# A change to a kernel

A Trainium2 kernel in raw Bass. Each change is traced through the code before it is run; then its result is given, and at the end why.

## The inputs

The reference program's inputs, by name, type and shape:

~~~text
L0_attn_hidden_states: float32 [4, 1024, 256]
L0_attn_Wq: float32 [256, 256]
L0_attn_Wk: float32 [256, 128]
L0_attn_Wv: float32 [256, 128]
L0_attn_Wo: float32 [256, 256]
L0_ffn_w1: float32 [1024, 256]
L0_ffn_b1: float32 [1024]
L0_ffn_w2: float32 [256, 1024]
L0_ffn_b2: float32 [256]
~~~

## The kernel

This version passes the check below. Parts that the changes do not touch are left out, as marked.

~~~python
from contextlib import ExitStack
import concourse.bass as bass
from concourse import mybir
F32 = mybir.dt.float32
F32R = mybir.dt.float32r
BF16 = mybir.dt.bfloat16
I32 = mybir.dt.int32
ALU = mybir.AluOpType
ACT = mybir.ActivationFunctionType
AX_X = mybir.AxisListType.X
RMAX = bass.bass_isa.ReduceOp.max
P = 128
WIN = 128
# ... lines 14 to 20 stand in the diff
TC = CH // P
def kernel_program(nc, x, Wq, Wk, Wv, Wo, w1, b1, w2, b2, out):
    B, S, D = x.shape
    F = w1.shape[0]
    T = S // P
    NC = S // CH
    KD = D // P
    FT = F // P
    H, HD = 16, D // 16
    KVH = Wk.shape[1] // HD
    REP = H // KVH
    QT = H * HD // P
    HT = P // HD
    NQ = 4
# ... lines 35 to 37 left out
    KROWS = NPART * HD
    SHIFT_ROWS = 3
    KEEPN = max(1, int(KEEP * S))
    VW = HD + 1
    assert (KD, QT, NC, T, KVH * HD) == (2, 2, 2, 8, P)
    STEPS = [(c, g, kb) for c in range(NC) for g in range(H // NQ) for kb in range(TC * (c + 1))]
    NSTEP = len(STEPS)
    NG = NC * H // NQ
    GROUP_END = [max(i for i, (c, g, _) in enumerate(STEPS) if c * (H // NQ) + g == n) for n in range(NG)]
    C1 = GROUP_END[H // NQ - 1] + 1
# ... lines 48 to 51 left out
        c, _, kb = STEPS[i]
        return TC * c <= kb + 1 < TC * (c + 1)
    def spans(i):
        c, _, kb = STEPS[i]
        lo = P * max(0, kb - TC * c)
        return lo, min(CH, max(lo, P * (kb + 2 - TC * c)))
    with ExitStack() as ctx:
        def sb(name, shape, dt=F32):
            return ctx.enter_context(nc.sbuf_tensor(name, shape, dt))
        def sem(name):
            s = ctx.enter_context(nc.semaphore(name))
            sems.append(s)
            return s
        sems = []
        ident = sb("ident", [P, P])
        ones = sb("ones", [P, P])
        before = sb("before", [P, P], BF16)
        after = sb("after", [P, P], BF16)
# ... lines 70 to 77 left out
        b2_bc = sb("b2_bc", [P, D])
# ... lines 79 to 81 left out
        shift = sb("shift", [P, 1])
        exact_flag = sb("exact_flag", [P, 1], I32)
        xn = sb("xn", [P, T, D])
        xT_hi = sb("xT_hi", [P, KD, S], F32R)
        xT_lo = sb("xT_lo", [P, KD, S], F32R)
# ... lines 87 to 92 left out
        near_mask = sb("near_mask", [P, T, P], BF16)
        mask_ident = sb("mask_ident", [P, P], BF16)
        key_bias = sb("key_bias", [P, T])
        landmark = sb("landmark", [P, T])
# ... lines 97 to 104 stand in the diff
        attT = sb("attT", [P, QT, CH])
        den = sb("den", [P, P])
        rden = den
        rden_bc = sb("rden_bc", [P, QT, CH])
        resid = sb("resid", [P, CH])
        stats = sb("stats", [P, T, 6])
        mv = sb("mv", [P, T, 2])
        root_in = sb("root_in", [P, T + 1])
        root = sb("root", [P, T + 1])
        root_t = sb("root_t", [P, T + 1])
# ... lines 115 to 133 stand in the diff
        w_nat = scratch[:, 0:KD * NW].rearrange("p (k n) -> p k n", k=KD)
        wk_rep = scratch[:, KD * NW:KD * NW + KD * D].rearrange("p (k n) -> p k n", k=KD)
        gram = scratch[:, KD * (NW + D):KD * (NW + D) + D]
        sc_ps = ctx.enter_context(nc.psum_tensor("sc_ps", [P, 4, CH], F32))
        att_ps = ctx.enter_context(nc.psum_tensor("att_ps", [P, 2, CH], F32))
        aux_ps = ctx.enter_context(nc.psum_tensor("aux_ps", [P, 2, CH], F32))
        dve_chain, act_chain, pool_chain = sem("dve_chain"), sem("act_chain"), sem("pool_chain")
        w1_in, w2_in, wqkv_in, wo_in, b_in, x_in = (sem(n) for n in ("w1_in", "w2_in", "wqkv_in", "wo_in", "b_in", "x_in"))
        consts_done, wabs_done, wtotal_done, tern_done, wT_done = (
            sem(n) for n in ("consts_done", "wabs_done", "wtotal_done", "tern_done", "wT_done"))
        wnat_split, gram_done, gram_sum_done, bound_sum_done, bound_ps_done, bound_max_done, bound_root_done = (
            sem(n) for n in ("wnat_split", "gram_done", "gram_sum_done", "bound_sum_done", "bound_ps_done",
                             "bound_max_done", "bound_root_done"))
        aux_done = sem("aux_done")
# ... lines 148 to 163 stand in the diff
            def f(ins):
                counter[0] += 1
                ins.then_inc(chain, 1)
                eng.wait_ge(chain, counter[0])
            return f
        def clear_semaphores():
            with nc.Block(no_gpsimd_drain=True) as block:
                @block.sync
                def _(sp):
                    lo = min(s.num for s in sems)
                    assert [s.num for s in sems] == list(range(lo, lo + len(sems)))
                    sp.sem_clear(range(lo, lo + len(sems)))
        with nc.Block(no_gpsimd_drain=True) as block:
            @block.sync
            def _(sp):
                sp.dma_start(w1_nat, w1.rearrange("(t p) d -> p t d", p=P)).then_inc(w1_in, 16)
                sp.dma_start(w2_nat, w2.rearrange("(t p) f -> p t f", p=P)).then_inc(w2_in, 16)
                sp.dma_start(b1_sb[:, :], b1.rearrange("(t p) -> p t", p=P), allow_slow_non_contiguous=True).then_inc(b_in, 16)
                sp.dma_start(b2_bc[0:1, :], b2.rearrange("(a n) -> a n", a=1)).then_inc(b_in, 16)
                sp.wait_ge(b_in, 32)
                sp.wait_ge(x_in, 16)
            @block.scalar
            def _(act):
                act.dma_start(w_nat[:, :, 0:D], Wq.rearrange("(k p) n -> p k n", p=P)).then_inc(wqkv_in, 16)
                act.dma_start(w_nat[:, :, D:D + P], Wk.rearrange("(k p) n -> p k n", p=P)).then_inc(wqkv_in, 16)
                act.dma_start(w_nat[:, :, D + P:NW], Wv.rearrange("(k p) n -> p k n", p=P)).then_inc(wqkv_in, 16)
# ... lines 190 to 310 left out
        def row_maxima():
# ... lines 312 to 343 left out
            with nc.Fori(0, T) as t:
                with nc.Block(no_gpsimd_drain=True) as block:
# ... lines 346 to 357 left out
                    def _(dve):
# ... lines 359 to 363 left out
                        for h in range(H):
                            dve.wait_ge(sc_done, h + 1)
                            ps = sc_ps[:, 2 * (h % 2):2 * (h % 2) + 2, :].rearrange("p a n -> p (a n)")
                            dve.tensor_tensor(masked, ps, mask, ALU.add).then_inc(masked_done, 1)
                            dve.wait_ge(masked_done, h + 1)
                            lk(dve.tensor_reduce(row_max[:, h:h + 1], masked, AX_X, ALU.max))
                        dve.tensor_scalar(row_max, row_max, -1.0, None, ALU.mult).then_inc(max_done, 1)
# ... lines 371 to 374 left out
                        dve.tensor_tensor(parts[:, 2, :], left, parts[:, 1, :], ALU.subtract).then_inc(max_split, 1)
                    @block.scalar
                    def _(act):
                        act.wait_ge(max_row_done, 1)
                        act.activation(parts[:, 0, :], aux_ps[0:H, 0, 0:P], ACT.Copy).then_inc(aux_first, 1)
                    @block.sync
                    def _(sp):
                        sp.wait_ge(max_split, 1)
                        for r in range(SHIFT_ROWS):
                            sp.dma_start(q_stack[KROWS + r:KROWS + r + 1, :, bass.ds(t * P, P)],
# ... lines 385 to 415 stand in the diff
                return [(n,) + j[1:] for n, j in enumerate(jobs) if lo <= j[0] < hi]
            bank_of, used = [], [0, 0]
            for j in jobs:
                if j[1] == "ffn_down" and j[3]:
                    bank_of.append(bank_of[-1])
                    continue
                bank = sum(used) % 2
# ... lines 423 to 425 left out
            with nc.Block(no_gpsimd_drain=True) as block:
                @block.sync
                def _(sp):
                    def stack_q(c):
                        cs = slice(c * CH, (c + 1) * CH)
                        for i in range(NPART):
                            for m in range(QT):
                                sp.dma_start(q_stack[i * HD:(i + 1) * HD, m * HT:(m + 1) * HT, cs],
                                             q_parts[:, m, QPART[i], cs]).then_inc(stack_in[c], 16)
# ... lines 435 to 456 stand in the diff
                                sp.dma_start(rden_bc[:, m, s * P:(s + 1) * P],
                                             src.unsqueeze(1).to_broadcast([HT, HD, P])).then_inc(rden_in, 16)
# ... lines 459 to 491 stand in the diff
                def _(pe):
                    def job(n, kind, *a):
                        bank, before_it = bank_of[n]
                        ps = aux_ps[:, bank, :]
                        if before_it and not (kind == "ffn_down" and a[1]):
                            pe.wait_ge(aux_free[bank], before_it)
                        if kind == "ffn_up":
                            c, f, _ = a
                            for k in range(KD):
                                for part in (xT_hi, xT_lo):
                                    last = pe.matmul(ps, w1T[:, k, f * P:(f + 1) * P], part[:, k, c * CH:(c + 1) * CH],
                                                     start=(k == 0 and part is xT_hi), stop=(k == KD - 1 and part is xT_lo))
# ... lines 504 to 518 stand in the diff
                                                 start=(k == 0), stop=(k == KD - 1))
                        elif kind == "transpose":
                            k, c = a
                            pe.wait_ge(xn_done, TC * (c + 1))
                            for q in range(TC):
                                last = pe.transpose(ps[:, q * P:(q + 1) * P], xn[:, c * TC + q, k * P:(k + 1) * P], ident[:, :])
                        elif kind in ("k_proj", "q_proj"):
                            m, c = a if kind == "q_proj" else (QT, a[0])
                            pe.wait_ge(xT_done, KD * NC)
                            ws, xs = slice(m * P, (m + 1) * P), slice(c * CH, (c + 1) * CH)
                            mms = [(w, xp, k) for k in range(KD) for w, xp in ((wqkv_hi, xT_hi), (wqkv_hi, xT_lo), (wqkv_lo, xT_hi))]
                            for i, (w, xp, k) in enumerate(mms):
                                last = pe.matmul(ps, w[:, k, ws], xp[:, k, xs], start=(i == 0), stop=(i == len(mms) - 1))
                        elif kind == "v_proj":
                            for q in range(TC):
                                t = a[0] * TC + q
                                mms = [(xp, w, k) for k in range(KD) for xp, w in ((xT_hi, wqkv_hi), (xT_lo, wqkv_hi), (xT_hi, wqkv_lo))]
# ... lines 536 to 551 stand in the diff
                                t = a[0] * TC + q
                                last = pe.transpose(ps[:, q * P:(q + 1) * P], score[:, t:t + 1].to_broadcast([P, P]), ident[:, :])
                        elif kind == "dilate":
                            pe.wait_ge(lm_done, 1)
                            for i in range(3):
                                last = pe.matmul(ps[:, 0:T], band[:, i, :], lm_pad[:, i:i + T], start=(i == 0), stop=(i == 2))
                        last.then_inc(aux_done, 1)
                    def scores(i, u):
# ... lines 560 to 567 stand in the diff
                                pe.wait_ge(exp_done, 2 * (i - 1) + u + 1)
                            for hh in range(2):
                                h = g * NQ + 2 * u + hh
                                last = pe.matmul(sc_ps[:, 2 * u + hh, lo:CH], k_stack[0:KROWS + SHIFT_ROWS, h // REP, kb * P:(kb + 1) * P],
                                                 q_stack[0:KROWS + SHIFT_ROWS, h, c * CH + lo:(c + 1) * CH], start=True, stop=(near == lo))
                            if near > lo:
                                first = 0 if has_tri(i) else kb + 1
                                end = kb + 2 if has_local(i) else 1
                                for hh in range(2):
                                    last = pe.matmul(sc_ps[:, 2 * u + hh, lo:near], mask_ident[:, :], near_mask[:, first:end:kb + 1, :],
                                                     start=False, stop=True)
                            last.then_inc(sc_done, 1)
                    def values(i):
# ... lines 581 to 590 left out
                        last.then_inc(pv_done, 1)
# ... lines 592 to 611 left out
                def _(act):
                    def job(n, kind, *a):
                        bank, before_it = bank_of[n]
                        ps = aux_ps[:, bank, :]
                        if kind == "ffn_up":
# ... lines 617 to 623 stand in the diff
                            act.wait_ge(aux_done, n + 1)
                            act.activation(xT_hi[:, k, c * CH:(c + 1) * CH], ps, ACT.Copy).then_inc(aux_first, 1)
                        elif kind in ("k_proj", "q_proj"):
                            dst = k_parts[:, 0, a[0] * CH:(a[0] + 1) * CH] if kind == "k_proj" else \
                                q_parts[:, a[0], 0, a[1] * CH:(a[1] + 1) * CH]
                            act.wait_ge(aux_done, n + 1)
                            if main and kind == "q_proj":
                                act.wait_ge(stack_in[1], 16 * NPART * QT)
                            act.activation(dst, ps, ACT.Copy).then_inc(aux_first, 1)
                        elif kind == "v_proj":
                            act.wait_ge(aux_done, n + 1)
                            for q in range(TC):
                                t = a[0] * TC + q
                                last = act.activation(v_sb[:, t, 0:KVH * VW].rearrange("p (j w) -> p j w", w=VW)[:, :, 0:HD],
                                                      ps[:, q * P:(q + 1) * P].rearrange("p (j d) -> p j d", d=HD), ACT.Copy)
                            last.then_inc(aux_free[bank], 1)
                        elif kind == "score_row":
                            act.wait_ge(aux_done, n + 1)
# ... lines 642 to 656 stand in the diff
                            act.wait_ge(sc_done, 2 * i + u + 1)
                            us = slice(2 * u, 2 * u + 2)
                            if near > lo:
                                last = act.activation(probs[:, i % 3, us, lo:near], sc_ps[:, us, lo:near], ACT.Exp,
                                                      bias=shift[:, 0:1], scale=HD ** -0.5)
                            if near < CH:
                                last = act.activation(probs[:, i % 3, us, near:CH], sc_ps[:, us, near:CH], ACT.Exp,
                                                      bias=key_bias[:, kb:kb + 1], scale=HD ** -0.5)
                            last.then_inc(exp_done, 1)
# ... lines 666 to 671 stand in the diff
                            exps(i)
# ... lines 673 to 694 stand in the diff
                    def rsqrt(m):
                        v, y, t = root_in[:, 0:m], root[:, 0:m], root_t[:, 0:m]
                        lk(dve.tensor_scalar(y.bitcast(I32), v.bitcast(I32), -0.5, 1597463007.0, ALU.mult, ALU.add))
                        lk(dve.tensor_scalar(v, v, -0.5, None, ALU.mult))
                        for _ in range(3):
                            lk(dve.tensor_tensor(t, v, y, ALU.mult))
                            lk(dve.tensor_tensor(t, t, y, ALU.mult))
# ... lines 702 to 734 stand in the diff
                            m = c * KD + k
# ... lines 736 to 749 stand in the diff
                            part = [(k_parts[:, r, c * CH:(c + 1) * CH] if kind == "k_proj" else
                                     q_parts[:, a[0], r, c * CH:(c + 1) * CH]) for r in range(3)]
                            dve.wait_ge(aux_first, first + 1)
                            ins = dve.tensor_tensor(resid[:, :], ps, part[0], ALU.subtract)
                            ins.then_inc(aux_free[bank], 1)
                            dve.wait_ge(aux_free[bank], before_it + 1)
                            lk(dve.tensor_copy(part[1], resid[:, :]))
                            ins = dve.tensor_tensor(part[2], resid[:, :], part[1], ALU.subtract)
                            if kind == "q_proj":
                                ins.then_inc(q_split, 1)
# ... lines 760 to 780 stand in the diff
                                dve.wait_ge(x_in, 16)
                            lk(dve.bn_stats(stats[:, k, :], xn[:, k, :]))
                            lk(dve.bn_aggr(mv[:, k, :], stats[:, k, :]))
                        elif k == T:
                            lk(dve.tensor_scalar(root_in[:, 0:T], mv[:, :, 1], LN_EPS, None, ALU.add))
                            rsqrt(T)
                            lk(dve.tensor_copy(rstd[:, :], root[:, 0:T]))
                    def normalise_x(t):
                        dve.tensor_scalar(xn[:, t, :], xn[:, t, :], mv[:, t, 0:1], rstd[:, t:t + 1], ALU.subtract, ALU.mult).then_inc(xn_done, 1)
# ... lines 790 to 803 stand in the diff
                    def rank(t):
                        if t == 0:
                            dve.wait_ge(score_done, 1)
# ... lines 807 to 820 stand in the diff
                            dve.tensor_scalar(lm_pad[:, 1:T + 1], score_t[:, :], float(KEEPN), None, ALU.is_lt).then_inc(lm_done, 1)
                    def group_out(n):
                        dve.wait_ge(pv_done, GROUP_END[n] + 1)
# ... lines 824 to 837 stand in the diff
                        for k in range(T):
                            normalise_x(k)
                    for j in jobs_at(-9, 0):
                        job(*j)
                    for i in range(last_step + 1 if not main else NSTEP + LAG):
                        for j in jobs_at(i - 0.5, i):
                            job(*j)
                        for j in jobs_at(i, i + 0.5):
                            job(*j)
                        if main:
# ... lines 848 to 884 stand in the diff
    import numpy as _np
    import concourse.bacc as _bacc
    from concourse import mybir as _mybir
    from concourse.bass_utils import run_bass_kernel_spmd as _run
# ... lines 889 to 899 left out
~~~

## The check

Each version is built for the chip and then run in the instruction-level simulator with its race detector on. The run must end, and the outputs must be finite and agree with the reference within bounds. A version can fail by a data race, a semaphore race, a deadlock, NaN or inf, wrong values, a read of memory that it has not written, or a refusal by the build. The simulator fills memory that was never written with NaN and refuses most reads of bytes that still belong to an earlier tile.

## Change 1, to the kernel above

~~~diff
--- before.py
+++ after.py
@@ -14,7 +14,6 @@
 KEEP, ALPHA, HOPS = 0.33, 0.7, 2
 NEG = 10000.0
 LN_EPS, DIV_EPS = 1e-5, 1e-6
-EXP_MAX = 88.0
 MASK_UNIT = 200.0
 BOUND_MAX = 32.0
 CH = 512
@@ -97,8 +96,6 @@
         hid = sb("hid", [P, 2, CH])
         h_hi = sb("h_hi", [P, FT, CH], F32R)
         h_lo = sb("h_lo", [P, FT, CH], F32R)
-        zbuf = sb("zbuf", [P, D])
-        ebuf = sb("ebuf", [P, D])
         gate = sb("gate", [P, TC, D])
         prod = sb("prod", [P, D])
         att_raw = sb("att_raw", [P, CH])
@@ -115,19 +112,17 @@
         rstd = sb("rstd", [P, T])
         ssq = sb("ssq", [P, T + 1])
         norm = sb("norm", [P, T + 1])
-        colsum = sb("colsum", [P, KD, NC])
-        mean = sb("mean", [P, KD])
-        mean_sq = sb("mean_sq", [P, KD])
-        mean_hl = sb("mean_hl", [P, KD, 2], F32R)
-        dots = sb("dots", [P, 2 * T + 2])
+        dots = sb("dots", [P, T])
         score = sb("score", [P, T])
         score_t = sb("score_t", [P, T])
         count = sb("count", [P, T, 4])
         lm_pad = sb("lm_pad", [P, T + 2], BF16)
         score_row = rden_bc[:, :, :].rearrange("p a n -> p (a n)")
         junk = resid[:, :].bitcast(BF16)
+        mean_row = prod
         w1_nat = probs[:, 0].rearrange("p a n -> p (a n)").rearrange("p (t d) -> p t d", d=D)
         w2_nat = probs[:, 1].rearrange("p a n -> p (a n)").rearrange("p (t f) -> p t f", f=F)
+        x_prev = hid[:, :, :].rearrange("p a n -> p (a n)").rearrange("p (t d) -> p t d", d=D)
         head_block = hid[:, 0, 0:P]
         w_tmp = probs[:, 2].rearrange("p a n -> p (a n)")
         scratch = q_parts[:, :, :, :].rearrange("p a b n -> p (a b n)").bitcast(F32)
@@ -148,16 +143,16 @@
         aux_free = [sem("aux_free0"), sem("aux_free1")]
         aux_first = sem("aux_first")
         var_done, std_root, xn_done, xT_done = (sem(n) for n in ("var_done", "std_root", "xn_done", "xT_done"))
-        mean_done, norm_in, norm_root, score_done, row_done, lm_done = (
-            sem(n) for n in ("mean_done", "norm_in", "norm_root", "score_done", "row_done", "lm_done"))
+        dots_done, score_done, row_done, lm_done = (
+            sem(n) for n in ("dots_done", "score_done", "row_done", "lm_done"))
         stack_in = [sem("stack_in0"), sem("stack_in1")]
         kstack_in, q_split = sem("kstack_in"), sem("q_split")
-        commit_done, mask_done = sem("commit_done"), sem("mask_done")
         sc_done, exp_done, pv_done = (sem(n) for n in ("sc_done", "exp_done", "pv_done"))
         att_out, att_in, rden_done, rden_in, attT_done = (
             sem(n) for n in ("att_out", "att_in", "rden_done", "rden_in", "attT_done"))
-        hid_split, z_done, ez_done, prod_done, y_done, xres_in, y_out = (
-            sem(n) for n in ("hid_split", "z_done", "ez_done", "prod_done", "y_done", "xres_in", "y_out"))
+        hid_split, hi_done, hid_split_pool, z_done, gate_done, prod_done, y_done, xres_in, y_out = (
+            sem(n) for n in ("hid_split", "hi_done", "hid_split_pool", "z_done", "gate_done", "prod_done", "y_done", "xres_in", "y_out"))
+        xprev_in = sem("xprev_in")
         masked_done, max_done, max_row_done, max_split, max_in = (
             sem(n) for n in ("masked_done", "max_done", "max_row_done", "max_split", "max_in"))
         def link(eng, chain, counter):
@@ -385,31 +380,38 @@
                                          parts[:, r, :]).then_inc(max_in, 16)
                         sp.wait_ge(max_in, 16 * SHIFT_ROWS)
                 clear_semaphores()
-        def jobs_of(main, prep):
+        def jobs_of(main, prep, prev):
             jobs = []
+            n_prev = TC if prev else 0
+            if prev:
+                jobs += [(4 + t // 2, "out_proj", TC + t, t) for t in range(TC)]
             if main:
-                jobs += [(1 + 2 * (2 * t + half), "ffn_down", t, half) for t in range(TC) for half in range(2)]
+                jobs += [(at, "ffn_down", i // 2, i % 2) for i, at in enumerate(FFN_DOWN_AT)]
                 jobs += [(C1 - 0.5, "ffn_up", 1, f, f) for f in range(FT)]
-                jobs += [(C1 + at, "out_proj", t) for t, at in enumerate((11, 13, 15, 16))]
+                jobs += [(C1 + at, "out_proj", t, n_prev + t) for t, at in enumerate((11, 13, 15, 16))]
                 jobs += [(C1 + 18 + 2 * t + half, "ffn_down", TC + t, half) for t in range(TC) for half in range(2)]
-                jobs += [(NSTEP + 5, "out_proj", TC + t) for t in range(TC)]
+            if main and not prep:
+                jobs += [(NSTEP + 5, "out_proj", TC + t, n_prev + TC + t) for t in range(TC)]
             if prep:
                 s = C1 if main else 0
                 jobs += [(s + 1 + KD * c + k, "transpose", k, c) for c in range(NC) for k in range(KD)]
                 jobs += [(s + 5 + c, "k_proj", c) for c in range(NC)]
-                jobs += [(s + 7, "mean_dot")]
+                jobs += [(s + 5, "mean_row")]
                 jobs += [(s + at, "q_proj", m, c) for (m, c), at in zip(((0, 0), (1, 0), (0, 1), (1, 1)), (8, 10, 12, 14))]
                 jobs += [(s + 17, "score_row", i) for i in range(2)]
                 jobs += [(s + 28, "dilate")]
                 jobs += [(NSTEP + 3, "v_proj", i) for i in range(2)]
                 jobs += [(NSTEP + 4, "ffn_up", 0, f, f + (FT if main else 0)) for f in range(FT)]
             return sorted(jobs, key=lambda j: j[0])
+        FFN_DOWN_AT = (6, 7, 9, 10, 11, 12, 13, 14)
         RANK_AT = 19
-        def turn(b, main, prep, x_next):
+        LN_AT = 5
+        def turn(b, main, prep, prev, x_next):
             if main:
                 with nc.If(exact != 0):
                     row_maxima()
-            jobs = jobs_of(main, prep)
+            jobs = jobs_of(main, prep, prev)
+            n_prev = TC if prev else 0
             S0 = C1 if main else 0
             last_step = NSTEP + 5
             def jobs_at(lo, hi):
@@ -435,22 +437,18 @@
                     def stack_k():
                         for i in range(NPART):
                             sp.dma_start(k_stack[i * HD:(i + 1) * HD, :, :], k_parts[:, KPART[i], :]).then_inc(kstack_in, 16)
-                    if main:
-                        stack_q(1)
-                    if prep and main:
-                        sp.dma_start(xn[:, :, :], x_next.rearrange("(t p) d -> p t d", p=P)).then_inc(x_in, 16)
                     def att_group(n):
                         c, g = n // (H // NQ), n % (H // NQ)
                         sp.wait_ge(att_out, n + 1)
-                        if c == 1 and g == 0:
-                            sp.wait_ge(aux_done, 1 + max(i for i, j in enumerate(jobs) if j[1] == "out_proj" and j[2] < TC))
+                        if g == 0 and (c == 1 or prev):
+                            sp.wait_ge(aux_done, 1 + [i for i, j in enumerate(jobs) if j[1] == "out_proj"][n_prev - 1 + c * TC])
                         h = g * NQ
                         for q in range(NQ):
                             row = (h % HT + q) * HD
                             sp.dma_start(attT[row:row + HD, h // HT, :], att_raw[32 * q:32 * q + HD, :]).then_inc(att_in, 16)
                         sp.dma_start(den[h * TC:(h + NQ) * TC, :], att_raw[HD:P:32, :]).then_inc(att_in, 16)
-                    def spread_rden(c):
-                        sp.wait_ge(rden_done, c + 1)
+                    def spread_rden(turn_no):
+                        sp.wait_ge(rden_done, turn_no + 1)
                         for m in range(QT):
                             for s in range(TC):
                                 src = rden[m * HT * TC + s:(m + 1) * HT * TC:TC, :]
@@ -459,33 +457,50 @@
                     if main:
                         xb = x[b].rearrange("(t p) d -> p t d", p=P)
                         ob = out[b].rearrange("(t p) d -> p t d", p=P)
+                        if prev:
+                            xp = x[b - 1].rearrange("(t p) d -> p t d", p=P)
+                            op = out[b - 1].rearrange("(t p) d -> p t d", p=P)
+                            spread_rden(0)
+                            sp.dma_start(x_prev, xp[:, TC:T, :]).then_inc(xprev_in, 16)
+                        if prep:
+                            sp.dma_start(xn[:, :, :], x_next.rearrange("(t p) d -> p t d", p=P)).then_inc(x_in, 16)
+                        stack_q(1)
+                        if prev:
+                            sp.wait_ge(y_done, TC)
+                            sp.dma_start(op[:, TC:T, :], x_prev).then_inc(y_out, 16)
                         for n in range(4):
                             att_group(n)
-                        spread_rden(0)
+                        spread_rden(int(prev))
+                        x_end = TC if prep else T
                         if prep:
                             sp.wait_ge(aux_done, n_transposes[-1] + 1)
-                        sp.dma_start(xn[:, :, :], xb).then_inc(xres_in, 16)
+                            sp.wait_ge(dots_done, T)
+                        sp.dma_start(xn[:, 0:x_end, :], xb[:, 0:x_end, :]).then_inc(xres_in, 16)
                         att_group(4)
                         if prep:
                             sp.wait_ge(q_split, 2)
                             stack_q(0)
                         att_group(5)
-                        sp.wait_ge(y_done, TC)
+                        sp.wait_ge(y_done, n_prev + TC)
                         sp.dma_start(ob[:, 0:TC, :], xn[:, 0:TC, :]).then_inc(y_out, 16)
                         att_group(6)
                         if prep:
                             sp.wait_ge(sc_done, 2 * NSTEP)
                             stack_k()
                         att_group(7)
-                        spread_rden(1)
-                        sp.wait_ge(y_done, 2 * TC)
-                        sp.dma_start(ob[:, TC:T, :], xn[:, TC:T, :]).then_inc(y_out, 16)
-                        sp.wait_ge(y_out, 32)
+                        if prep:
+                            sp.wait_ge(att_in, 16 * (NQ + 1) * NG)
+                        else:
+                            spread_rden(prev + 1)
+                            sp.wait_ge(y_done, n_prev + 2 * TC)
+                            sp.dma_start(ob[:, TC:T, :], xn[:, TC:T, :]).then_inc(y_out, 16)
+                        sp.wait_ge(y_out, 16 * (prev + 1 + (not prep)))
                     else:
                         sp.wait_ge(q_split, QT * NC)
                         stack_k()
                         stack_q(0)
                     if prep:
+                        sp.wait_ge(hid_split_pool, (1 + main) * FT // 2)
                         sp.wait_ge(stack_in[0], 16 * NPART * QT)
                         sp.wait_ge(kstack_in, 16 * NPART)
                 @block.tensor
@@ -504,15 +519,16 @@
                         elif kind == "ffn_down":
                             t, half = a
                             if t >= TC:
-                                pe.wait_ge(hid_split, FT)
+                                pe.wait_ge(hid_split, FT // 2)
+                                pe.wait_ge(hid_split_pool, FT // 2)
                             q = t % TC
                             for f in range(half * FT // 2, (half + 1) * FT // 2):
                                 for part in (h_hi, h_lo):
                                     last = pe.matmul(ps[:, 0:D], part[:, f, q * P:(q + 1) * P], w2T[:, f, :],
                                                      start=(f == 0 and part is h_hi), stop=(f == FT - 1 and part is h_lo))
                         elif kind == "out_proj":
-                            t, = a
-                            pe.wait_ge(attT_done, t // TC + 1)
+                            t, u = a
+                            pe.wait_ge(attT_done, u // TC + 1)
                             q = t % TC
                             for k in range(KD):
                                 last = pe.matmul(ps[:, 0:D], attT[:, k, q * P:(q + 1) * P], wo_sb[:, k, :],
@@ -536,16 +552,9 @@
                                 for i, (xp, w, k) in enumerate(mms):
                                     last = pe.matmul(ps[:, q * P:(q + 1) * P], xp[:, k, t * P:(t + 1) * P], w[:, k, D + P:NW],
                                                      start=(i == 0), stop=(i == len(mms) - 1))
-                        elif kind == "mean_dot":
-                            pe.wait_ge(mean_done, 1)
+                        elif kind == "mean_row":
                             for t in range(T):
-                                for k in range(KD):
-                                    for part in (xT_hi, xT_lo):
-                                        pe.matmul(ps[:, 2 * t:2 * t + 2], part[:, k, t * P:(t + 1) * P], mean_hl[:, k, :],
-                                                  start=(k == 0 and part is xT_hi), stop=(k == KD - 1 and part is xT_lo))
-                            for k in range(KD):
-                                last = pe.matmul(ps[:, 2 * T:2 * T + 1], ones[:, :], mean_sq[:, k:k + 1],
-                                                 start=(k == 0), stop=(k == KD - 1))
+                                last = pe.matmul(ps[:, 0:D], ones[:, :], xn[:, t, :], start=(t == 0), stop=(t == T - 1))
                         elif kind == "score_row":
                             pe.wait_ge(score_done, 1)
                             for q in range(TC):
@@ -560,8 +569,6 @@
                         c, g, kb = STEPS[i]
                         if i == C1 and u == 0:
                             pe.wait_ge(stack_in[1], 16 * NPART * QT)
-                        if i == 0 and u == 0:
-                            pe.wait_ge(mask_done, 1)
                         lo, near = spans(i)
                         if True:
                             if i >= 1:
@@ -617,7 +624,9 @@
                             c, f, u = a
                             act.wait_ge(aux_done, n + 1)
                             if u >= 2:
-                                act.wait_ge(hid_split, u - 1)
+                                act.wait_ge([hid_split, hid_split_pool][u % 2], u // 2)
+                            if u == 0 and prev:
+                                act.wait_ge(y_out, 16)
                             act.activation(hid[:, u % 2, :], ps, ACT.Gelu, bias=b1_sb[:, f:f + 1]).then_inc(aux_free[bank], 1)
                         elif kind == "transpose":
                             k, c = a
@@ -642,15 +651,12 @@
                             act.activation(score_row[:, a[0] * CH:(a[0] + 1) * CH], ps, ACT.Copy).then_inc(row_done, 1)
                             act.wait_ge(row_done, a[0] + 1)
                             act.sem_inc(aux_free[bank], 1)
-                        elif kind == "ffn_down" and a[1]:
-                            t = a[0]
-                            act.wait_ge(z_done, t + 1)
-                            act.activation(ebuf[:, :], ebuf[:, :], ACT.Exp, scale=-1.0).then_inc(ez_done, 1)
+                    def gates(c):
+                        act.wait_ge(z_done, TC * (c + 1))
+                        act.activation(gate[:, :, :], gate[:, :, :], ACT.Silu).then_inc(gate_done, 1)
                     def exps(i):
                         c, g, kb = STEPS[i]
                         lo, near = spans(i)
-                        if i == 0:
-                            act.wait_ge(commit_done, 1)
                         if i >= 3:
                             act.wait_ge(pv_done, i - 2)
                         for u in range(2):
@@ -666,6 +672,8 @@
                     for j in jobs_at(-9, 0):
                         job(*j)
                     for i in range(NSTEP if main else last_step + 1):
+                        if main and i == C1:
+                            gates(0)
                         for j in jobs_at(i - 0.5, i):
                             job(*j)
                         if main:
@@ -673,22 +681,28 @@
                         for j in jobs_at(i, i + 0.5):
                             job(*j)
                     if main:
+                        gates(1)
                         for j in jobs_at(NSTEP - 0.5, 999):
                             job(*j)
                 @block.gpsimd
                 def _(pool):
-                    def residual(t):
-                        if t == 0:
+                    def residual(t, u):
+                        if u == 0 and prev:
+                            pool.wait_ge(xprev_in, 16)
+                        if u == n_prev:
                             pool.wait_ge(xres_in, 16)
-                        pool.wait_ge(prod_done, t + 1)
-                        pool.tensor_tensor(xn[:, t, :], xn[:, t, :], prod[:, :], ALU.add).then_inc(y_done, 1)
-                    if main:
-                        for i in range(NSTEP):
-                            for _, kind, *a in jobs_at(i - 0.5, i + 0.5):
-                                if kind == "out_proj":
-                                    residual(a[0])
-                        for t in range(TC, T):
-                            residual(t)
+                        pool.wait_ge(prod_done, u + 1)
+                        x_tile = x_prev[:, t - TC, :] if u < n_prev else xn[:, t, :]
+                        pool.tensor_tensor(x_tile, x_tile, prod[:, :], ALU.add).then_inc(y_done, 1)
+                    def split_rest(f, u):
+                        pool.wait_ge(hi_done, u // 2 + 1)
+                        pool.tensor_tensor(h_lo[:, f, :], hid[:, u % 2, :], h_hi[:, f, :].bitcast(F32),
+                                           ALU.subtract).then_inc(hid_split_pool, 1)
+                    for _, kind, *a in jobs_at(-9, 999):
+                        if kind == "out_proj":
+                            residual(*a)
+                        if kind == "ffn_up" and a[2] % 2:
+                            split_rest(*a[1:])
                 @block.vector
                 def _(dve):
                     lk = link(dve, dve_chain, [0])
@@ -702,33 +716,39 @@
                             lk(dve.scalar_tensor_tensor(y, t, 1.5, y, ALU.add, ALU.mult))
                     def commit():
                         lk(dve.tensor_scalar(key_bias[:, :], landmark[:, :], -1.0, NEG, ALU.add, ALU.mult))
-                        dve.tensor_scalar(key_bias[:, :], key_bias[:, :], shift[:, 0:1], None, ALU.add).then_inc(commit_done, 1)
+                        lk(dve.tensor_scalar(key_bias[:, :], key_bias[:, :], shift[:, 0:1], None, ALU.add))
                         lk(dve.tensor_scalar(near_mask[:, 0, :], before[:, :], MASK_UNIT, None, ALU.mult))
                         for t in range(T - 1):
                             last = dve.tensor_scalar(near_mask[:, t + 1, :], before[:, :], landmark[:, t:t + 1], -MASK_UNIT, ALU.max, ALU.mult)
                         lk(last)
-                        dve.tensor_scalar(near_mask[:, 1:T, :], near_mask[:, 1:T, :], MASK_UNIT, None, ALU.add).then_inc(mask_done, 1)
+                        dve.tensor_scalar(near_mask[:, 1:T, :], near_mask[:, 1:T, :], MASK_UNIT, None, ALU.add)
                     def job(n, kind, *a):
                         bank, before_it = bank_of[n]
                         ps = aux_ps[:, bank, :]
                         if kind == "ffn_up":
                             c, f, u = a
                             dve.wait_ge(aux_free[bank], before_it + 1)
-                            lk(dve.tensor_copy(h_hi[:, f, :], hid[:, u % 2, :]))
-                            dve.tensor_tensor(h_lo[:, f, :], hid[:, u % 2, :], h_hi[:, f, :].bitcast(F32), ALU.subtract).then_inc(hid_split, 1)
+                            ins = dve.tensor_copy(h_hi[:, f, :], hid[:, u % 2, :])
+                            if u % 2:
+                                ins.then_inc(hi_done, 1)
+                            else:
+                                lk(ins)
+                                dve.tensor_tensor(h_lo[:, f, :], hid[:, u % 2, :], h_hi[:, f, :].bitcast(F32), ALU.subtract).then_inc(hid_split, 1)
                         elif kind == "ffn_down" and a[1]:
                             t = a[0]
                             dve.wait_ge(aux_done, n + 1)
-                            lk(dve.tensor_tensor(zbuf[:, :], ps[:, 0:D], b2_bc[:, :], ALU.add))
+                            dve.tensor_tensor(gate[:, t % TC, :], ps[:, 0:D], b2_bc[:, :], ALU.add).then_inc(z_done, 1)
+                            dve.wait_ge(z_done, t + 1)
                             dve.sem_inc(aux_free[bank], 1)
-                            dve.tensor_scalar(ebuf[:, :], zbuf[:, :], -EXP_MAX, None, ALU.max).then_inc(z_done, 1)
                         elif kind == "out_proj":
-                            t, = a
+                            t, u = a
                             dve.wait_ge(aux_done, n + 1)
-                            if t >= 1:
-                                dve.wait_ge(y_done, t)
+                            if u >= 1:
+                                dve.wait_ge(y_done, u)
+                            if u >= n_prev and t % TC == 0:
+                                dve.wait_ge(gate_done, t // TC + 1)
                             dve.tensor_tensor(prod[:, :], ps[:, 0:D], gate[:, t % TC, :], ALU.mult).then_inc(prod_done, 1)
-                            dve.wait_ge(prod_done, t + 1)
+                            dve.wait_ge(prod_done, u + 1)
                             dve.sem_inc(aux_free[bank], 1)
                         elif kind == "transpose":
                             k, c = a
@@ -736,14 +756,8 @@
                             dve.wait_ge(aux_first, m + 1)
                             dve.tensor_tensor(xT_lo[:, k, c * CH:(c + 1) * CH], ps,
                                               xT_hi[:, k, c * CH:(c + 1) * CH].bitcast(F32), ALU.subtract).then_inc(xT_done, 1)
-                            dve.tensor_reduce(colsum[:, k, c:c + 1], ps, AX_X, ALU.add).then_inc(aux_free[bank], 1)
-                            if m == KD * NC - 1:
-                                dve.wait_ge(aux_free[bank], before_it + 1)
-                                lk(dve.tensor_tensor(mean[:, :], colsum[:, :, 0], colsum[:, :, 1], ALU.add))
-                                lk(dve.tensor_scalar(mean[:, :], mean[:, :], 1.0 / S, None, ALU.mult))
-                                lk(dve.tensor_copy(mean_hl[:, :, 0], mean[:, :]))
-                                lk(dve.tensor_tensor(mean_hl[:, :, 1], mean[:, :], mean_hl[:, :, 0].bitcast(F32), ALU.subtract))
-                                dve.tensor_tensor(mean_sq[:, :], mean[:, :], mean[:, :], ALU.mult).then_inc(mean_done, 1)
+                            dve.wait_ge(xT_done, m + 1)
+                            dve.sem_inc(aux_free[bank], 1)
                         elif kind in ("k_proj", "q_proj"):
                             first = KD * NC + (a[0] if kind == "k_proj" else NC + a[1] * QT + a[0])
                             c = a[0] if kind == "k_proj" else a[1]
@@ -760,21 +774,16 @@
                                 dve.wait_ge(q_split, 1 + QT * c + a[0])
                             else:
                                 lk(ins)
-                        elif kind == "mean_dot":
+                        elif kind == "mean_row":
                             dve.wait_ge(aux_done, n + 1)
-                            dve.tensor_copy(dots[:, 0:2 * T + 1], ps[:, 0:2 * T + 1]).then_inc(aux_free[bank], 1)
+                            if n_prev:
+                                dve.wait_ge(y_done, n_prev)
+                            dve.tensor_scalar(mean_row[:, :], ps[:, 0:D], 1.0 / S, None, ALU.mult).then_inc(aux_free[bank], 1)
                             dve.wait_ge(aux_free[bank], before_it + 1)
-                            dve.tensor_copy(norm[:, 0:T], ssq[:, 0:T])
-                            lk(dve.tensor_copy(norm[:, T:T + 1], dots[:, 2 * T:2 * T + 1]))
                         elif kind == "dilate":
                             dve.wait_ge(aux_done, n + 1)
                             dve.tensor_scalar(landmark[:, :], ps[:, 0:T], 1.0, None, ALU.min).then_inc(aux_free[bank], 1)
-                    def silu(t):
-                        dve.wait_ge(ez_done, t + 1)
-                        e = ebuf[:, :]
-                        lk(dve.tensor_scalar(e, e, 1.0, None, ALU.add))
-                        lk(dve.reciprocal(e, e))
-                        lk(dve.tensor_tensor(gate[:, t % TC, :], zbuf[:, :], e, ALU.mult))
+                            dve.wait_ge(aux_free[bank], before_it + 1)
                     def layer_norm(k):
                         if k < T:
                             if k == 0 and main:
@@ -790,14 +799,20 @@
                         dve.wait_ge(xn_done, t + 1)
                         lk(dve.scalar_tensor_tensor(resid[:, 0:D], xn[:, t, :], 1.0, xn[:, t, :], ALU.mult, ALU.mult,
                                                     accum_out=ssq[:, t:t + 1]))
+                    def token_dot(t):
+                        ins = dve.scalar_tensor_tensor(resid[:, 0:D], xn[:, t, :], 1.0, mean_row[:, :], ALU.mult, ALU.mult,
+                                                       accum_out=dots[:, t:t + 1])
+                        ins.then_inc(dots_done, 1)
+                        dve.wait_ge(dots_done, t + 1)
                     def token_scores():
-                        lk(dve.tensor_copy(root_in[:, :], norm[:, :]))
+                        lk(dve.scalar_tensor_tensor(resid[:, 0:D], mean_row[:, :], 1.0, mean_row[:, :], ALU.mult, ALU.mult,
+                                                    accum_out=ssq[:, T:T + 1]))
+                        lk(dve.tensor_copy(root_in[:, :], ssq[:, :]))
                         rsqrt(T + 1)
-                        lk(dve.tensor_tensor(norm[:, :], norm[:, :], root[:, :], ALU.mult))
-                        lk(dve.tensor_tensor(score_t[:, :], dots[:, 0:2 * T:2], dots[:, 1:2 * T:2], ALU.add))
+                        lk(dve.tensor_tensor(norm[:, :], ssq[:, :], root[:, :], ALU.mult))
                         lk(dve.tensor_scalar(root_t[:, 0:T], norm[:, 0:T], norm[:, T:T + 1], DIV_EPS, ALU.mult, ALU.add))
                         lk(dve.reciprocal(root_t[:, 0:T], root_t[:, 0:T]))
-                        lk(dve.tensor_tensor(score_t[:, :], score_t[:, :], root_t[:, 0:T], ALU.mult))
+                        lk(dve.tensor_tensor(score_t[:, :], dots[:, :], root_t[:, 0:T], ALU.mult))
                         lk(dve.tensor_scalar(score_t[:, :], score_t[:, :], -(1.0 - ALPHA), None, ALU.mult))
                         lk(dve.tensor_scalar(score[:, :], norm[:, 0:T], ALPHA, None, ALU.mult))
                         dve.tensor_tensor(score[:, :], score[:, :], score_t[:, :], ALU.add).then_inc(score_done, 1)
@@ -807,14 +822,14 @@
                             dve.wait_ge(row_done, 2)
                         own, at = score[:, t:t + 1], slice(t * P, (t + 1) * P)
                         if t > 0:
-                            lk(dve.tensor_scalar(junk[:, 0:t * P], score_row[:, 0:t * P], own, 0.0, ALU.is_ge, ALU.add,
-                                                 accum_out=count[:, t, 0:1]))
+                            dve.tensor_scalar(junk[:, 0:t * P], score_row[:, 0:t * P], own, 0.0, ALU.is_ge, ALU.add,
+                                              accum_out=count[:, t, 0:1])
                         if t < T - 1:
-                            lk(dve.tensor_scalar(junk[:, 0:S - (t + 1) * P], score_row[:, (t + 1) * P:S], own, 0.0, ALU.is_gt, ALU.add,
-                                                 accum_out=count[:, t, 1:2]))
-                        lk(dve.scalar_tensor_tensor(junk[:, 0:P], score_row[:, at], own, before[:, :], ALU.is_ge, ALU.mult,
+                            dve.tensor_scalar(junk[:, (t + 1) * P:S], score_row[:, (t + 1) * P:S], own, 0.0, ALU.is_gt, ALU.add,
+                                              accum_out=count[:, t, 1:2])
+                        lk(dve.scalar_tensor_tensor(junk[:, at], score_row[:, at], own, before[:, :], ALU.is_ge, ALU.mult,
                                                     accum_out=count[:, t, 2:3]))
-                        lk(dve.scalar_tensor_tensor(junk[:, 0:P], score_row[:, at], own, after[:, :], ALU.is_gt, ALU.mult,
+                        lk(dve.scalar_tensor_tensor(junk[:, at], score_row[:, at], own, after[:, :], ALU.is_gt, ALU.mult,
                                                     accum_out=count[:, t, 3:4]))
                         if t == T - 1:
                             lk(dve.tensor_reduce(score_t[:, :], count[:, :, :], AX_X, ALU.add))
@@ -824,14 +839,15 @@
                         if n >= 1:
                             dve.wait_ge(att_in, 16 * (NQ + 1) * n)
                         dve.tensor_copy(att_raw[:, :], att_ps[:, n % 2, :]).then_inc(att_out, 1)
-                    def reciprocals(c):
-                        dve.wait_ge(att_in, 16 * (NQ + 1) * (H // NQ) * (c + 1))
+                    def reciprocals(groups):
+                        if groups:
+                            dve.wait_ge(att_in, 16 * (NQ + 1) * groups)
                         dve.reciprocal(rden[0:H * TC, :], den[0:H * TC, :]).then_inc(rden_done, 1)
-                    def normalise_heads(c):
-                        dve.wait_ge(rden_in, 16 * QT * TC * (c + 1))
+                    def normalise_heads(turn_no):
+                        dve.wait_ge(rden_in, 16 * QT * TC * (turn_no + 1))
                         dve.tensor_tensor(attT[:, :, :], attT[:, :, :], rden_bc[:, :, :], ALU.mult).then_inc(attT_done, 1)
-                    if main:
-                        commit()
+                    if prev:
+                        reciprocals(0)
                     if prep and not main:
                         for k in range(T + 1):
                             layer_norm(k)
@@ -848,37 +864,41 @@
                             for n in range(NG):
                                 if GROUP_END[n] + LAG == i:
                                     group_out(n)
-                            for _, kind, *a in jobs_at(i - 1.5, i - 0.5):
-                                if kind == "ffn_down" and a[1]:
-                                    silu(a[0])
+                            if prev and i == 3:
+                                normalise_heads(0)
                             if i == C1 + 5:
-                                reciprocals(0)
+                                reciprocals(NG // 2)
                             if i == C1 + 8:
-                                normalise_heads(0)
-                            if prep and 2 <= i < T // 2 + 3:
-                                for k in range(2 * (i - 2), min(2 * (i - 2) + 2, T + 1)):
+                                normalise_heads(int(prev))
+                            if prep and LN_AT <= i < LN_AT + T // 2 + 1:
+                                for k in range(2 * (i - LN_AT), min(2 * (i - LN_AT) + 2, T + 1)):
                                     layer_norm(k)
-                            if prep and T // 2 + 3 <= i < T + 3:
-                                normalise_x(2 * (i - T // 2 - 3))
-                                normalise_x(2 * (i - T // 2 - 3) + 1)
+                            if prep and 0 <= i - LN_AT - T // 2 - 1 < T // 2:
+                                normalise_x(2 * (i - LN_AT - T // 2 - 1))
+                                normalise_x(2 * (i - LN_AT - T // 2 - 1) + 1)
                         if prep:
-                            if i == S0 + 9:
+                            if S0 + 6 <= i < S0 + 10:
+                                token_dot(2 * (i - S0 - 6))
+                                token_dot(2 * (i - S0 - 6) + 1)
+                            if i == S0 + 10:
                                 token_scores()
                             if S0 + RANK_AT <= i < S0 + RANK_AT + T:
                                 rank(i - S0 - RANK_AT)
+                    if prep:
+                        commit()
                     if main:
                         for j in jobs_at(NSTEP + LAG - 0.5, 999):
-                            if j[1] == "ffn_up" and j[3] == 4 or j[1] == "out_proj" and j[2] == TC and not prep:
-                                reciprocals(1)
                             if j[1] == "out_proj" and j[2] == TC:
-                                normalise_heads(1)
+                                reciprocals(NG)
+                                normalise_heads(prev + 1)
                             job(*j)
             clear_semaphores()
         exact = nc.values_load(exact_flag[0:1, 0:1], min_val=0, max_val=1)
-        turn(None, False, True, None)
-        with nc.Fori(0, B - 1) as b:
-            turn(b, True, True, x[b + 1])
-        turn(B - 1, True, False, None)
+        turn(None, False, True, False, None)
+        turn(0, True, True, False, x[1])
+        with nc.Fori(1, B - 1) as b:
+            turn(b, True, True, True, x[b + 1])
+        turn(B - 1, True, False, True, None)
 _INS = ["L0_attn_hidden_states", "L0_attn_Wq", "L0_attn_Wk", "L0_attn_Wv", "L0_attn_Wo",
         "L0_ffn_w1", "L0_ffn_b1", "L0_ffn_w2", "L0_ffn_b2"]
 def kernel(**inputs):
~~~

### Trace

1. Hunks in order.
- 14/97: drops `EXP_MAX`, `zbuf`, `ebuf`.
- 115: `dots` shrinks to [P,T]; `mean_row = prod`; `x_prev` becomes a view of `hid`.
- 148: semaphores replaced; adds `dots_done`, `hi_done`, `hid_split_pool`, `gate_done`, `xprev_in`.
- 385: `prev` jobs; out_proj carries a running number `u`; new `FFN_DOWN_AT`, `LN_AT`.
- 435/459: SP order; `att_group`, `spread_rden`, `x_prev` load and store, partial `xn` reload.
- 504-560: PE waits; `mean_row` matmul on `ones` and `xn`; `mask_done` wait removed.
- 617-673: ACT hid waits, `gates(c)` with Silu; `commit_done` wait removed.
- Pool: `residual(t, u)`, `split_rest`.
- 702-848: DVE commit, jobs, `token_dot`, `rank`, reciprocals.
- Tail: four turns instead of three.

2. Constants. c=0 has 4*4 steps and c=1 has 4*8, so C1=16 and NSTEP=48. `w1_nat` views 4*512 floats as rows of D=256, so FT=8. TC=4, T=8, KD=2.

3. Mask handoff. `commit()` now closes the preceding turn. Does it overwrite `key_bias` or `near_mask` still in use? Before it, DVE runs `group_out(7)`, which does `dve.wait_ge(pv_done, 48)`. The last values follow the last exps and score matmuls, so both buffers are idle. Its input `landmark` comes from dilate at 16+28=44, now followed by `dve.wait_ge(aux_free[bank], before_it + 1)`. The next reader is in the next block. The final `near_mask` write has no increment, but it is on DVE, and `no_gpsimd_drain` exempts only Pool from the block's drain. Closed.

4. Deferred second half. Turn b leaves raw `attT`, `den` and `gate`; SP ends on `sp.wait_ge(att_in, 16 * (NQ + 1) * NG)`, 640, so the DMAs have landed. The next turn runs `reciprocals(0)` (rden_done 1), `spread_rden(0)` (waits 1), `normalise_heads(0)` at i=3 (rden_in 128), and out_proj u=0..3 at 4,4,5,5 (attT_done 1). For c=0: rden_done 2, rden_in 256, u=4..7, attT_done 2. Last turn: 3, 384, u=8..11, attT_done 3. Every count agrees with its wait.

5. Can `att_group(0)` overwrite `attT` or `den` early? It waits for aux_done of out_proj entry n_prev-1+0=3, the last previous one; that matmul followed `normalise_heads(0)`, which followed all spread DMAs. Group 4 uses entry 7 with prev, 3 without; both are t=3 of c=0. Closed.

6. Does SP's earlier `y_done` wait create a cycle? SP has already issued the spread, `x_prev`, `xn` and `stack_q(1)`. It waits y_done 4 from jobs at 4 and 5, which need only the spread and `xprev_in`. DVE first needs an att_group DMA in `group_out(1)`, at 7+LAG, after those jobs. No cycle.

7. `gate`. Previous out_proj reads it on DVE at 4 and 5; the first new write is ffn_down half 1 at 7. z_done reaches 4 by job 14, and `gates(0)` at i=16 waits for 4. Out_proj t=0 at 27 waits gate_done 1. The c=1 writes start at 35, after the last c=0 read at 32. `gates(1)` waits 8, reached at 41. The fresh out_proj t=4 waits gate_done 2. The paired ffn_down jobs stay adjacent at 6 to 14 and 34 to 41, so the shared-bank rule holds.

8. `hid` split. Even u goes to DVE (`hid_split`), odd u to Pool (`hid_split_pool`). ACT at u=2 waits hid_split 1, at u=3 hid_split_pool 1, and at u=15 pool 7. Pool u=1 waits hi_done 1, which follows DVE's copy and its wait on gelu. PE needs 4 and 4 for c=1: u=0,2,4,6 and 1,3,5,7. Pool's write of `h_lo` against c=0 ffn_down readers is ordered because DVE waited `aux_done` for those jobs before `hi_done`. SP's end wait is (1+main)*4: 8 or 4, exactly the totals. Operands are SBUF, which Pool may use. The Trainium skill does not say whether Pool treats float32r output specially.

9. `x_prev` in `hid`. 1024 floats equal TC*256. The prior turn's Pool reads are waited for. Gelu u=0 waits `y_out` 16. Could the later `ob` store satisfy it? That store needs y_done 8, hence out_proj at 27, whose PSUM bank needs earlier ffn_up jobs released by ACT after that wait. Ordered. Final y_out: 16, 32 and 48 for the three main turns; stores issued are one, two and three.

10. `mean_row` in `prod`. It is written at job 21 after `y_done >= n_prev`, read by `token_dot` at i=22..25 and `token_scores` at 26; the next prod write is job 27 on DVE. PE reads `xn` after transposes that waited xn_done 8. SP reloads `xn[:, 0:4]` after dots_done 8, which follows the mean matmul and all dots. The k_proj/mean_row interleave leaves aux_first numbering alone, since mean_row does not increment it. PSUM use is 256 fp32, inside one bank. Closed.

11. `score_t` uses `dots` of [P,8]; `ssq` has T+1 columns and column T gets mean·mean before `root_in` copies it. `norm` is rewritten from `ssq`. The arithmetic matches the old sum.

12. `rank` loses two links. The unlinked instructions write disjoint parts of `junk` (1024 bf16) and separate `count` columns. Is a later read safe? The skill's VectorE page warns that the next operation may read stale data without a semaphore or an intervening operation. Here two linked instructions follow on the FIFO engine before any reader, and their wait covers completion of what precedes them. `token_dot` waits on `dots_done` each time. Closed.

13. `score_row` aliases `rden_bc`: ACT writes it after score_done (i=26), past the read at 24; rank ends at i=42, before the next turn's spread.

14. Job tuples: `jobs_at` gives (n, kind, ...), so `residual(*a)` gets (t,u) and `split_rest(*a[1:])` gets (f,u); `j[2] == TC` after the loop matches only the fresh out_proj. All increments are consumed before the clear.

15. `row_maxima` now runs with `gate`, `attT`, `den`, `near_mask` and `key_bias` live across it. Its scratch definitions are left out, and it runs only if `exact` is set, so no fault follows from the printed lines.

16. Weighing: no printed fault. The riskiest new access is the `x_prev` overlay of `hid`, closed by `act.wait_ge(y_out, 16)`. Residual risks are the unseen scratch in `row_maxima` and Pool's float32r output. The forecast is a pass.

Verdict before the run: it passes the check (chance of passing: 77 in 100).

### Result

The version passed the check.

## Why change 1 passed

A near version failed with a data race:

~~~text
RaceCondition: Single-core race (core 0)
READ(landmark) without proper synchronization with prior op WRITE(landmark) which is DVE instruction #356, but this READ is only synchronized with DVE instructions through #355.
Prior Instruction I-3313 : DVE TensorScalarPtr wait:S[aux_done]>=42 out=[dt.float32@landmark_set:[[8, 128], [1, 8]]] in=[dt.float32@aux_ps_set+512:[[1024, 128], [1, 8]], 1] op0=AluOpType.min reverse0=False op1=AluOpType.bypass reverse1=False apply_transpose=False is_tensor_scalar_addr=False is_scalar_tensor_tensor=False is_tensor_tensor_scan=False negate_second_output=False  update:S[aux_free1]++1
[cut]
~~~

From that version to this one:

~~~diff
--- before.py
+++ after.py
@@ -784,4 +784,5 @@
                             dve.wait_ge(aux_done, n + 1)
                             dve.tensor_scalar(landmark[:, :], ps[:, 0:T], 1.0, None, ALU.min).then_inc(aux_free[bank], 1)
+                            dve.wait_ge(aux_free[bank], before_it + 1)
                     def layer_norm(k):
                         if k < T:
~~~

The place most easily broken is the handoff of `landmark` inside the DVE stream. The dilate job writes it with `dve.tensor_scalar(landmark[:, :], ps[:, 0:T], 1.0, None, ALU.min).then_inc(aux_free[bank], 1)`. Change 1 moves `commit()` from the start of a turn to the end of the preceding one, so its first instruction, `lk(dve.tensor_scalar(key_bias[:, :], landmark[:, :], -1.0, NEG, ALU.add, ALU.mult))`, now reads `landmark` in the same block as the write. Before the change, the block's end and `clear_semaphores()` lay between them.

The added `dve.wait_ge(aux_free[bank], before_it + 1)` makes DVE wait for that write's own increment. The near version lacks only this line. Its message names the write (DVE instruction #356, I-3313, updating `aux_free1`) and says the read of `landmark` is synchronized only through #355. The reading instruction is cut off; it is likely the first one of `commit()`.

The rule is that program order on DVE does not make a read-after-write safe. The message enforces it, and the Trainium skill's VectorE page states it for trn2. That page also says one intervening DVE op removes the stale read it measured; whether the near version would read stale on the chip is not run.

The trace in hindsight. The forecast was right. Step 3 decided it: it saw `commit()` move behind dilate and quoted the wait that orders the `landmark` write; the near run confirms that line. Step 8's counts are right: "8 or 4" are the totals of the turns with `prep`, the only ones in which SP waits on `hid_split_pool`; in the last turn its total of 4 is waited for by PE in `pe.wait_ge(hid_split_pool, FT // 2)`. Step 14's "All increments are consumed before the clear" is too wide: in a main turn with `prep`, `gates(1)` raises `gate_done` to 2 and no wait asks for 2, because that turn's `out_proj` for t=4 is left to the next turn. Step 15 rested on left-out lines, and step 6's LAG timing on an unprinted value. The pass settles the float32r doubt of step 8 for build and simulator only.

To carry over. When a consumer is moved from the next block into the block of its producer on the same DVE queue, check that a wait on the producer's own increment or on that of a later DVE compute instruction, or an explicit drain, stands before the read.
